# A change to a kernel

A Trainium2 kernel in raw Bass. Each change is traced through the code before it is run; then its result is given, and at the end why.

## The inputs

The reference program's inputs, by name, type and shape:

~~~text
x: float32 [2, 512, 512]
ctx_1024: float32 [2, 1024, 256]
mask_BxS2_bf1: bool [2, 1024]
L0_attn_Wq: float32 [512, 2048]
L0_attn_Wk: float32 [512, 2048]
L0_attn_Wv: float32 [512, 2048]
L0_attn_Wo: float32 [2048, 512]
L0_xattn_Wq: float32 [512, 2048]
L0_xattn_Wk: float32 [256, 2048]
L0_xattn_Wv: float32 [256, 2048]
L0_xattn_Wo: float32 [2048, 512]
L0_xattn_gq: float32 [128]
L0_xattn_gk: float32 [128]
L0_ffn_gate_up_proj: float32 [4, 512, 1024]
L0_ffn_down_proj: float32 [4, 512, 512]
L1_attn_W_K: float32 [16, 128, 512]
L1_attn_W_Q: float32 [16, 128, 512]
L1_attn_W_V: float32 [16, 128, 512]
L1_attn_W_O: float32 [512, 2048]
L1_xattn_Wq: float32 [512, 2048]
L1_xattn_Wk: float32 [256, 1024]
L1_xattn_Wv: float32 [256, 1024]
L1_xattn_Wo: float32 [2048, 512]
L1_ffn_w_gate: float32 [1408, 512]
L1_ffn_w_up: float32 [1408, 512]
L1_ffn_w_down: float32 [512, 1408]
L1_ffn_up_reorder_index: int32 [512]
L1_ffn_down_reorder_index: int32 [1408]
~~~

## The kernel

This version passes the check below. Parts that the changes do not touch are left out, as marked.

~~~python
import numpy as np
import concourse.bass as bass
from concourse import mybir
from contextlib import ExitStack
F32, BF16, U8, I32 = mybir.dt.float32, mybir.dt.bfloat16, mybir.dt.uint8, mybir.dt.int32
ALU = mybir.AluOpType
ACT = mybir.ActivationFunctionType
AX = mybir.AxisListType
B, S, D, H, HD, SC, DC = 2, 512, 512, 16, 128, 1024, 256
P = 128
TOK = B * S
UNITS = B * H
QT = S // P
NT = TOK // P
XC, CC = D // P, DC // P
NEG = -1.0e30
EPS = 1e-5
ISQ = float(1.0 / np.sqrt(HD))
CREDIT = 8
LAG = 3
class Layer:
# ... lines 22 to 27 stand in the diff
        return 2 * (n // 4) + (n % 2 if self.gqa else n % 4 // 2)
    def batch(self, n):
        return n % 4 // 2 if self.gqa else n % 2
    def kvslot(self, n):
        return n // 2 % 2 if self.gqa else n % 2
    def new_kv(self, n):
        return not self.gqa or n % 2 == 0
    def jobs(self, n, qt):
        if not -1 <= n < UNITS - 1:
            return []
        if self.rms:
            plan = [[("K", 0)], [("KN", 0), ("K", 1)], [("KN", 1), ("Q", 0)], [("QN", 0), ("V", 0), ("V", 1)]]
        elif self.halves == 2:
            plan = [[("K", 0)], [("K", 1)], [("Q", 0)], [("V", 0), ("V", 1)]]
            if not self.new_kv(n + 1):
                plan = [[], [("Q", 0)], [], []]
        else:
            plan = [[("Q", 0)], [("K", 0)], [], [("V", 0)]]
        return plan[qt]
    def width(self, qt):
        return P * (qt + 1) if self.causal else self.kv
    def split_plan(self, n, qt):
        if n // 4 >= H // 2 - 1:
            return None, []
        if self.causal:
            if n % 4 in (1, 3):
                return n % 4 // 2, {2: [("kv", 0), ("kv", 1)], 3: [("q", 0), ("q", 1)]}.get(qt, [])
        elif n % 4 in (2, 3):
            j = n % 4 - 2
            if self.gqa and j == 1:
                return j, {0: [("q", 0)], 1: [("q", 1)]}.get(qt, [])
            return j, {0: [("kv", 0), ("q", 0)], 1: [("kv", 1)], 2: [("q", 1)]}.get(qt, [])
        return None, []
    def job_list(self, n):
        return [j for qt in range(QT) for j in self.jobs(n, qt)]
    def before(self, n, qt=0, kinds=("K", "KN", "Q", "QN", "V")):
        return (sum(j[0] in kinds for m in range(-1, n) for j in self.job_list(m))
                + sum(j[0] in kinds for q in range(qt) for j in self.jobs(n, q)))
LAYERS = [Layer("self0", S, XC, causal=True, rope=True), Layer("cross0", SC, CC, rms=True, unrolled=True),
          Layer("self1", S, XC, causal=True), Layer("cross1", SC, CC, gqa=True, masked=True)]
FFN_I, E = 512, 4
FI = 1408
IT = FI // P
STAGES = ["self0", "cross0", "ffn0", "self1", "cross1", "ffn1"]
FP8_MAX = 448.0
BY_ACT = ("K", "Q", "V")
def build(nc, a, out, kept):
    ctx = ExitStack()
    with ctx:
        def sb(name, shape, dt, where=ctx):
            return where.enter_context(nc.sbuf_tensor(name, shape, dt))
        sem = lambda name: ctx.enter_context(nc.semaphore(name))
        xf = sb("xf", [P, NT, D], F32)
        xT = [sb(f"xT_{s}", [P, XC, TOK], BF16) for s in ("hi", "lo")]
        cT = [sb(f"cT_{s}", [P, CC, B * SC], BF16) for s in ("hi", "lo")]
        oT = [sb(f"oT_{s}", [P, H, TOK], BF16) for s in ("hi", "lo")]
        raw_q = sb("raw_q", [P, 2, 512], F32)
        raw_kv = sb("raw_kv", [P, 2, 1024], F32)
        wq = [sb(f"wq_{s}", [P, 2, XC, HD], BF16) for s in ("hi", "lo")]
        wkv = [sb(f"wkv_{s}", [P, 2, 2 * XC * HD], BF16) for s in ("hi", "lo")]
        ident = sb("ident", [P, P], F32)
        idb = sb("idb", [P, P], BF16)
        causal_bias = sb("causal_bias", [P, 512], BF16)
        stat = sb("stat", [P, NT, 6], F32)
        mv = sb("mv", [P, NT, 2], F32)
        rstd = sb("rstd", [P, NT], F32)
        half_neg = sb("half_neg", [P, QT], F32)
        ones = sb("ones", [P, P], F32)
        idx = sb("idx", [P, IT], I32)
        q_max, q_inv, q_up, q_scale = (sb(x, [P, 48], F32) for x in ("q_max", "q_inv", "q_up", "q_scale"))
        nb = sb("nb", [P, 2], F32)
        rs = sb("rs", [P, 2], F32)
        ri = sb("ri", [P, 2], F32)
        ps = ctx.enter_context(nc.psum_tensor("ps", [P, 8, 512], F32))
        S_BANK, O_BANK, M_BANK = 0, 4, 6
        w_in = [sem("w_in0"), sem("w_in1")]
        x_in, const_in, const_ok = sem("x_in"), sem("const_in"), sem("const_ok")
        w_split = sem("w_split")
        pool_seq, dve_seq = sem("pool_seq"), sem("dve_seq")
        job_mm, job_hi, job_lo = sem("job_mm"), sem("job_hi"), sem("job_lo")
        sq_ok, k_log, k_norm, q_norm = sem("sq_ok"), sem("k_log"), sem("k_norm"), sem("q_norm")
# ... lines 109 to 115 stand in the diff
        w_hi, rope_mul, max_neg = sem("w_hi"), sem("rope_mul"), sem("max_neg")
        gu_in, d_in = [sem("gu_in0"), sem("gu_in1")], [sem("d_in0"), sem("d_in1")]
        gu_hi, d_hi, gate_lo, up_lo, d_lo = (sem(x) for x in ("gu_hi", "d_hi", "gate_lo", "up_lo", "d_lo"))
        gu_mm, silu_ok, prod_ok, inter_hi, inter_lo = (sem(x) for x in ("gu_mm", "silu_ok", "prod_ok", "inter_hi", "inter_lo"))
        idx_in, q_a, q_s, q_ok, s_kept, s_in, wt_in, row_y = (
            sem(x) for x in ("idx_in", "q_a", "q_s", "q_ok", "s_kept", "s_in", "wt_in", "row_y"))
        wd_in, q_kept = [sem("wd_in0"), sem("wd_in1")], [sem(f"q_kept{i}") for i in range(4)]
        x_amax, x_scaled, qx_ok, qx_mm, qx_T = (sem(x) for x in ("x_amax", "x_scaled", "qx_ok", "qx_mm", "qx_T"))
        t_amax, t_scaled, t_sum, qt_ok, qt_mm, qt_T = (sem(x) for x in ("t_amax", "t_scaled", "t_sum", "qt_ok", "qt_mm", "qt_T"))
        fg_mm, fu_mm, g_ok, u_ok, fs_ok, fy_ok = (sem(x) for x in ("fg_mm", "fu_mm", "g_ok", "u_ok", "fs_ok", "fy_ok"))
        idb_ok = sem("idb_ok")
        row_in = [sem(f"row_in{i}") for i in range(11)]
        by_name = {L.name: L for L in LAYERS}
        names = STAGES
        stages = [by_name.get(n) for n in names]
        ledger, c = [], dict(job=0, hi=0, lo=CREDIT, sq=0, nrm=0, rope=0, s=0, u=0, whi=0, split=0, win0=0, win1=0, ln=0, seq=0)
        for L in stages:
            if L is None:
                ledger.append(dict(c))
                c["ln"] += NT
                continue
            if L.name == "cross0":
                c["split"] += 4; c["whi"] += 4; c["win0"] += 32; c["win1"] += 32
            ledger.append(dict(c))
            c["job"] += L.before(UNITS + 1)
            c["hi"] += L.before(UNITS + 1, kinds=BY_ACT)
            c["lo"] += L.before(UNITS + 1)
            if L.rms:
                c["sq"] += L.before(UNITS + 1, kinds=("K", "Q"))
                c["nrm"] += L.before(UNITS + 1, kinds=("KN", "QN"))
            if L.rope:
                c["rope"] += L.before(UNITS + 1, kinds=("K", "Q"))
            c["s"] += UNITS * QT
            c["u"] += UNITS
            c["split"] += 2 * H
            c["whi"] += (3 * H // 2 if L.gqa else 2 * H) + H
            c["win0"] += 16 * (2 * H // 2) + 16 * (H // 2)
            c["win1"] += 16 * ((1 if L.gqa else 2) * H // 2) + 16 * (H // 2)
            c["ln"] += NT
        def units(engine, unit, L):
            if L.unrolled:
                for n in range(UNITS):
                    unit(n, None)
                return
            unit(0, None)
            with engine.Fori(0, 7) as it:
                for i in range(4):
                    unit(1 + i, it)
            for n in range(UNITS - 3, UNITS):
                unit(n, None)
        def at(f, n, it):
            return f(n) if it is None else it * (f(n + 4) - f(n)) + f(n)
        def behind(n, qt, k):
            return n + (qt - k) // QT, (qt - k) % QT
        def token_cols(li, t):
            b, e = t // 4, t % 4
            if stages[li] is not None and stages[li].causal:
# ... lines 173 to 175 left out
        for li, L in enumerate(stages):
# ... lines 177 to 205 left out
            if L is None:
# ... lines 207 to 213 left out
            if L.rope:
# ... lines 215 to 227 left out
            m["ph"] = sb(f"ph{li}", [P, 2, L.kv], BF16, s)
            m["pl"] = sb(f"pl{li}", [P, 2, L.kv], BF16, s)
            m["wo"] = [sb(f"wo{li}_{k}", [P, H, D], BF16, s) for k in hl]
            tail = [t[:, H // 2:, :].rearrange("p h n -> p (h n)") for t in m["wo"]]
            m["pT"] = [t[:, 0:QT * L.kt * P].rearrange("p (i k q) -> p i k q", i=QT, k=L.kt) for t in tail]
            if L.causal:
                m["wy"], m["wr"] = sb(f"wy{li}", [P, (6 if L.rope else 11) * D], F32, s), sb(f"wr{li}", [P, 4 * D], BF16, s)
# ... lines 235 to 266 left out
        def _(sp):
# ... lines 268 to 284 left out
            for li, L in enumerate(stages):
                if names[li] == "ffn0":
                    m = mem[li]
                    sp.wait_ge(o_mm, ledger[li]["u"])
                    for e in range(E):
                        if e == 1:
                            sp.wait_ge(y_mm, ledger[li]["ln"])
                        if e >= 2:
                            sp.wait_ge(gate_lo, e - 1)
                            sp.wait_ge(up_lo, e - 1)
                        sp.dma_start(m["raw_gu"][e % 2], a["gu"][e]).then_inc(gu_in[e % 2], 16)
                        if e >= 2:
                            sp.wait_ge(d_lo, e - 1)
                        sp.dma_start(m["raw_d"][e % 2], a["down"][e]).then_inc(d_in[e % 2], 16)
                    continue
                if names[li] == "ffn1":
                    continue
                c, base = ledger[li], ledger[li]["split"]
                if L.rope:
                    sp.dma_start(mem[li]["cos"][:, :], a["cos"]).then_inc(const_in, 16)
                    sp.dma_start(mem[li]["sin"][:, :], a["sin"]).then_inc(const_in, 16)
                if L.name == "cross0":
                    for k in range(4):
                        sp.wait_ge(w_split, base - 4 + k - 1)
                        sp.dma_start(raw_kv[:, k % 2, :], a["ctxT"][:, k, :]).then_inc(w_in[k % 2], 16)
                cols = 2 * L.chunks * HD
                def qkv(g, j, free):
                    if free is not None:
                        sp.wait_ge(w_split, free)
                    sp.dma_start(raw_q[:, j, :], a["wq" + L.name][bass.ds(2 * g + j, 1), :, :].rearrange("o p n -> p (o n)")).then_inc(w_in[j], 16)
                    if not L.gqa:
                        sp.dma_start(raw_kv[:, j, 0:cols], a["wkv" + L.name][bass.ds(2 * g + j, 1), :, :].rearrange("o p n -> p (o n)")).then_inc(w_in[j], 16)
                    elif j == 0:
                        sp.dma_start(raw_kv[:, j, 0:cols], a["wkv" + L.name][bass.ds(g, 1), :, :].rearrange("o p n -> p (o n)")).then_inc(w_in[j], 16)
                for j in range(2):
                    qkv(0, j, None if li == 0 else base + j - 1)
                if L.rms:
                    sp.wait_ge(ln_x, NT * li)
                    sp.dma_start(mem[li]["g"][:, :], a["gqk"]).then_inc(const_in, 16)
                if L.masked:
                    sp.wait_ge(ln_x, NT * li)
                    sp.dma_start(mem[li]["m8"][:, :, :], a["mask"].partition_broadcast(P)).then_inc(const_in, 16)
                    sp.wait_ge(q_a, len(ITEMS))
                    sp.dma_start(kept["s"].rearrange("(c p) -> p c", p=P), q_scale[:, 0:X_COL], allow_slow_non_contiguous=True).then_inc(s_kept, 16)
                def wo(h):
                    j = h % 2
                    sp.wait_ge(w_split, base + H + h - 1)
                    sp.dma_start(raw_q[:, j, :], a["wo" + L.name][h:h + 1, :, :].rearrange("o p n -> p (o n)")).then_inc(w_in[j], 16)
# ... lines 333 to 347 stand in the diff
                        sp.wait_ge(w_split, at(lambda n: base + 2 * (n // 4) + j + 1, n, it))
                        pair = at(lambda n: n // 4 + 1, n, it)
                        qkv(pair, j, None)
                    if n == UNITS - 3:
                        wo(0)
                        wo(1)
                    for qt in range(QT):
                        if n or qt:
                            transposed(*((n, it, qt - 1) if qt else (n - 1, it, QT - 1)))
                        k = QT * (n - UNITS + 3) + qt - 2
                        if 0 <= k < 6:
                            wo(k + 2)
                units(sp, unit, L)
                transposed(UNITS - 1, None, QT - 1)
                wo(8)
                wo(9)
                for k in EARLY.get(L.name, ()):
                    keep(k)
                if L.rms:
                    sp.wait_ge(o_mm, c["u"] + UNITS)
                    sp.wait_ge(p_lo, c["s"] + QT * UNITS)
                    load_down(11)
                    load_down(12)
                for h in range(10, H):
                    wo(h)
                    if L.rms and h in (11, 12):
                        keep(h)
                        load_down(h + 2)
                for k in LATER.get(L.name, ())[2 if L.rms else 0:]:
                    keep(k)
                if L.masked:
                    sp.wait_ge(job_mm, c["job"] + L.before(UNITS + 1))
                    for i in range(4):
                        sp.wait_ge(q_kept[i], 16 * sum(kept_slot(k) == i for k in range(len(ITEMS))))
                    for ch in range(2 * XC + IT):
                        sp.dma_start_transpose(*turned(ch)).then_inc(wt_in, 16)
                    sp.wait_ge(s_kept, 16)
                    sp.wait_ge(o_mm, c["u"] + UNITS)
                    sp.wait_ge(p_lo, c["s"] + QT * UNITS)
                    sp.dma_start(mem[names.index("ffn1")]["sB"][:, :], kept["s"].partition_broadcast(P)).then_inc(s_in, 16)
            sp.wait_ge(ln_x, NT * len(stages))
            sp.dma_start(out.rearrange("b (p e) d -> p b e d", e=4), xf[:, :, :]).then_inc(out_ok, 16)
            sp.wait_ge(out_ok, 16)
        @block.gpsimd
        def _(pool):
            nseq = [0]
            def own(ins):
# ... lines 395 to 452 left out
            for li, L in enumerate(stages):
# ... lines 454 to 459 left out
                if L is not None and L.rms:
                    pool.wait_ge(const_in, 48)
                    nc.gpsimd.tensor_tensor(m["gg"][:, :], m["g"][:, 0:1], m["g"][:, 1:2], ALU.mult).then_inc(const_ok, 1)
                if L is not None and L.masked:
# ... lines 464 to 494 left out
                def rope(n, it, qt, jobs):
                    for x, (kind, _) in enumerate(jobs):
# ... lines 497 to 503 left out
                        pool.wait_ge(rope_mul, at(lambda n: c["rope"] + 2 * (n + 1) + r + 1, n, it))
# ... lines 505 to 510 left out
                def unit(n, it):
                    for qt in range(QT):
                        if L.rope:
                            rope(n, it, qt, L.jobs(n, qt))
# ... lines 515 to 523 left out
                        k = QT * (n - UNITS + 3) + qt - 1
                        if 0 <= k < 8:
                            split_wo(k)
                for qt in range(QT):
                    if L.rope:
                        rope(-1, None, qt, L.jobs(-1, qt))
# ... lines 530 to 532 left out
                if L.causal:
                    pool.wait_ge(idx_in, 16)
                    for k in range(0, 11) if L.rope else range(15, 26):
                        gather(k)
                pool.wait_ge(o_mm, c["u"] + UNITS)
# ... lines 538 to 540 left out
                pieces = range(0) if following is None else range(0 if following.rms else 4, 6)
# ... lines 542 to 549 left out
        def _(act):
# ... lines 551 to 573 left out
            for li, L in enumerate(stages):
                c, m = ledger[li], mem[li]
                if L is not None and li:
# ... lines 577 to 635 left out
                def job_parts(n, it, qt, jobs):
                    b, u = L.batch(n + 1), n + 1
                    for x, (kind, half) in enumerate(jobs):
                        if kind not in BY_ACT:
                            continue
                        bank = ps[:, M_BANK + (L.before(n, qt) + x) % 2, :]
                        act.wait_ge(job_mm, at(lambda n: c["job"] + L.before(n, qt) + x + 1, n, it))
                        if kind == "V":
                            nc.scalar.activation(m["v"][0][:, L.kvslot(u), 4 * half:4 * half + 4, :], bank.rearrange("p (t d) -> p t d", d=HD), ACT.Copy).then_inc(job_hi, 1)
                        elif L.rope:
                            r = ("Q", "K").index(kind)
                            nc.scalar.activation(m["swap"][0:64, r, :], bank[64:128, :], ACT.Copy)
                            nc.scalar.activation(m["swap"][64:128, r, :], bank[0:64, :], ACT.Copy).then_inc(job_hi, 1)
                        else:
                            if L.rms:
                                nc.scalar.activation(m["sq"][:, :], bank, ACT.Square).then_inc(sq_ok, 1)
                            if kind == "Q":
                                nc.scalar.activation(m["q"][0][:, u % 2, :], bank, ACT.Copy).then_inc(job_hi, 1)
                            else:
                                o = m["k"][0][:, L.kvslot(u), half * 512:half * 512 + 512]
                                if L.rms:
                                    nc.scalar.activation(o, bank, ACT.Copy, scale=m["gg"][:, 0:1]).then_inc(job_hi, 1)
                                else:
                                    nc.scalar.activation(o, bank, ACT.Copy).then_inc(job_hi, 1)
                def key_norms(n, it, qt, jobs):
                    for x, (kind, half) in enumerate(jobs):
                        if (kind, half) == ("KN", 1):
                            act.wait_ge(job_lo, at(lambda n: c["lo"] + L.before(n, qt) + x + 1, n, it))
                            r = m["rk"][:, (n + 1) % 2, :]
                            nc.scalar.activation(r, r, ACT.Ln).then_inc(k_log, 1)
                            act.wait_ge(k_log, at(lambda n: n + 2, n, it))
                            nc.scalar.activation(r, r, ACT.Exp, scale=-0.5).then_inc(k_norm, 1)
                def rotated(n, it, qt, jobs):
                    for kind, _ in jobs:
                        if kind in ("K", "Q"):
                            r = ("Q", "K").index(kind)
                            act.wait_ge(rope_sum, at(lambda n: c["rope"] + 2 * (n + 1) + r + 1, n, it))
                            nc.scalar.activation(m[kind.lower()][0][:, (n + 1) % 2, :], m["rot"][:, r, :], ACT.Copy).then_inc(rope_hi, 1)
                def heads_out(n, it):
                    pb = L.batch(n)
                    act.wait_ge(o_mm, at(lambda n: c["u"] + n + 1, n, it))
                    o = oT[0][:, bass.ds(at(L.head, n, it), 1), pb * S:(pb + 1) * S]
                    src = ps[:, O_BANK + n % 2, :].rearrange("p (o n) -> p o n", o=1)
                    if L.masked:
                        nc.scalar.activation(o, src, ACT.Copy, scale=m["any"][:, pb:pb + 1]).then_inc(o_hi, 1)
                    else:
                        nc.scalar.activation(o, src, ACT.Copy).then_inc(o_hi, 1)
                def rounded(n, it, qt):
# ... lines 684 to 695 stand in the diff
                        if L.rms:
# ... lines 697 to 702 stand in the diff
                        if L.rope and qt > 0:
                            rotated(n, it, qt - 1, L.jobs(n, qt - 1))
                        if L.rms:
                            key_norms(n, it, qt, L.jobs(n, qt))
                if L.rms:
                    act.wait_ge(const_ok, 5)
                if L.masked:
                    act.wait_ge(const_ok, 7)
                for qt in range(QT):
                    job_parts(-1, None, qt, L.jobs(-1, qt))
                    if L.rope:
                        rotated(-1, None, qt, L.jobs(-1, qt))
# ... lines 715 to 721 stand in the diff
                    scaled_weights(k)
                heads_out(UNITS - 1, None)
                for k in LATER.get(L.name, ()):
                    scaled_weights(k)
                if stages[li + 1] is None and names[li + 1] == "ffn1":
                    for t in range(NT):
                        scaled_x(mem[li + 1], t)
                        if t >= 4:
                            turned_x(mem[li + 1], t - 4)
                else:
                    for t in range(NT):
                        x_part(li + 1, NT * (li + 1) + t, t, t)
        @block.vector
        def _(dve):
            nseq = [0]
            def own(ins):
                nseq[0] += 1
                ins.then_inc(dve_seq, 1)
                dve.wait_ge(dve_seq, nseq[0])
            dve.sem_inc(job_lo, CREDIT)
            dve.sem_inc(s_max, CREDIT)
            dve.sem_inc(o_lo, CREDIT)
            def x_part(li, n, t, bank):
                dve.wait_ge(x_hi, n + 1)
                sl = token_cols(li, t)
                nc.vector.tensor_tensor(xT[1][:, :, sl], ps[:, bank, :].rearrange("p (c n) -> p c n", c=XC), xT[0][:, :, sl], ALU.subtract).then_inc(x_lo, 1)
            for t in range(NT):
                x_part(0, t, t, t)
            def quantise(k):
                (kind, i), y = ITEMS[k], item_buffers(k)[0]
                if kind == "gu":
                    dve.wait_ge(row_in[local(k)], 16 * (1 if k < 11 or local(k) >= 11 else 2))
                else:
                    dve.wait_ge(wd_in[i % 2], 16 * (i // 2 + 1))
                scales(column(k), y).then_inc(q_a, 1)
            def round_item(k):
                y, M, q = item_buffers(k)
                dve.wait_ge(q_s, k + 1)
                steps(M)
                own(nc.vector.scalar_tensor_tensor(out=y, in0=M, scalar=HALF_UP, in1=y, op0=ALU.max, op1=ALU.add))
                if local(k) >= (1 if ITEMS[k][0] == "d" else 4):
                    dve.wait_ge(q_kept[kept_slot(k)], kept_count(k))
                nc.vector.scalar_tensor_tensor(out=q, in0=M, scalar=HALF_UP, in1=y, op0=ALU.max, op1=ALU.subtract, reverse1=True).then_inc(q_ok, 1)
            def quantise_run(ks):
                for k in ks:
                    if k == ks[0]:
                        quantise(k)
# ... lines 769 to 787 left out
            for li, L in enumerate(stages):
# ... lines 789 to 886 left out
                def job_parts(n, it, qt, jobs, kinds=("K", "KN", "Q", "QN", "V")):
                    u = n + 1
                    for x, (kind, half) in enumerate(jobs):
# ... lines 890 to 904 left out
                        elif L.rope:
# ... lines 906 to 908 left out
                            nc.vector.tensor_tensor(m["q"][1][:, u % 2, :], bank, m["q"][0][:, u % 2, :], ALU.subtract).then_inc(job_lo, 1)
                        else:
                            o, hi = (m["k"][k][:, L.kvslot(u), half * 512:half * 512 + 512] for k in (1, 0))
                            if L.rms:
                                nc.vector.scalar_tensor_tensor(out=o, in0=bank, scalar=m["gg"][:, 0:1], in1=hi, op0=ALU.mult, op1=ALU.subtract).then_inc(job_lo, 1)
                            else:
                                nc.vector.tensor_tensor(o, bank, hi, ALU.subtract).then_inc(job_lo, 1)
                def rotated(n, it, qt, jobs):
                    for kind, _ in jobs:
                        if kind in ("K", "Q"):
                            r = ("Q", "K").index(kind)
                            dve.wait_ge(rope_hi, at(lambda n: c["rope"] + 2 * (n + 1) + r + 1, n, it))
                            o, hi = (m[kind.lower()][k][:, (n + 1) % 2, :] for k in (1, 0))
                            nc.vector.tensor_tensor(o, m["rot"][:, r, :], hi, ALU.subtract).then_inc(rope_lo, 1)
                def heads_out(n, it):
                    pb = L.batch(n)
                    dve.wait_ge(o_hi, at(lambda n: c["u"] + n + 1, n, it))
                    o, hi = (oT[k][:, bass.ds(at(L.head, n, it), 1), pb * S:(pb + 1) * S] for k in (1, 0))
                    src = ps[:, O_BANK + n % 2, :].rearrange("p (o n) -> p o n", o=1)
                    if L.masked:
                        nc.vector.scalar_tensor_tensor(out=o, in0=src, scalar=m["any"][:, pb:pb + 1], in1=hi, op0=ALU.mult, op1=ALU.subtract).then_inc(o_lo, 1)
                    else:
                        nc.vector.tensor_tensor(o, src, hi, ALU.subtract).then_inc(o_lo, 1)
                def scores(n, it, qt):
                    w = L.width(qt)
                    dve.wait_ge(s_mm, at(lambda n: c["s"] + QT * n + qt + 1, n, it))
                    if behind(n, qt, 2)[0] >= 0:
                        dve.wait_ge(p_lo, at(lambda n: c["s"] + QT * n + qt - 1, n, it))
                    if L.rms and qt == 0:
                        dve.wait_ge(k_norm, at(lambda n: n + 1, n, it))
                        dve.wait_ge(q_norm, at(lambda n: n + 1, n, it))
                    dve.nop(nofuse=True)
                    bank = ps[:, S_BANK + 2 * (qt % 2):S_BANK + 2 * (qt % 2) + L.halves, :].rearrange("p a n -> p (a n)")[:, 0:w]
                    kw = dict(out=m["p"][:, qt % 2, 0:w], in0=bank, scalar=3.0e38, op1=ALU.min, accum_out=nb[:, qt % 2:qt % 2 + 1])
                    if L.rms:
                        kw.update(scalar=-3.0e38, op1=ALU.max, accum_out=m["mx"][:, qt % 2:qt % 2 + 1])
                    if L.causal:
                        ins = nc.vector.tensor_tensor_reduce(in1=causal_bias[:, 512 - w:512], scale=-ISQ, op0=ALU.add, **kw)
                    elif L.masked:
                        ins = nc.vector.tensor_tensor_reduce(in1=m["mb"][:, L.batch(n), :], scale=-ISQ, op0=ALU.add, **kw)
                    else:
                        ins = nc.vector.tensor_tensor_reduce(in1=m["rk"][:, n % 2, :], scale=m["nq"][:, n % 2, qt:qt + 1], op0=ALU.mult, **kw)
                    ins.then_inc(s_max, 1)
                def inverse(n, it, qt):
                    dve.wait_ge(p_exp, at(lambda n: c["s"] + QT * n + qt + 1, n, it))
                    nc.vector.reciprocal(ri[:, qt % 2:qt % 2 + 1], rs[:, qt % 2:qt % 2 + 1]).then_inc(r_inv, 1)
                def remainder(n, it, qt):
# ... lines 956 to 962 stand in the diff
                                                   in1=m["ph"][:, qt % 2, 0:w], op0=ALU.mult, op1=ALU.subtract).then_inc(p_lo, 1)
# ... lines 964 to 975 stand in the diff
                        if L.rope and qt > 0:
                            rotated(n, it, qt - 1, L.jobs(n, qt - 1))
                if L.rope:
                    dve.wait_ge(const_in, 32)
                    dve.wait_ge(const_ok, 2)
                if L.rms:
                    dve.wait_ge(const_ok, 5)
                if L.masked:
                    dve.wait_ge(const_in, 64)
                    nc.vector.tensor_reduce(m["any"][:, :], m["m8"][:, :, :], AX.X, ALU.max).then_inc(const_ok, 1)
                    dve.wait_ge(const_ok, 7)
                for qt in range(QT):
                    job_parts(-1, None, qt, L.jobs(-1, qt))
# ... lines 989 to 995 stand in the diff
                quantise_run(LATER.get(L.name, ()))
                last_attention = names[li + 1] == "ffn1"
                for k in range(NT + 3):
                    if k < NT:
                        residual(k)
                    if 0 <= k - 1 < NT:
                        normalise(k - 1)
                        if last_attention:
                            dve.wait_ge(ln_x, c["ln"] + k)
                            scales(X_COL + k - 1, xf[:, k - 1, :]).then_inc(x_amax, 1)
                    if 0 <= k - 2 < NT and last_attention:
                        round_x(mem[li + 1], k - 2)
                    if 0 <= k - 3 < NT and not last_attention:
                        x_part(li + 1, NT * (li + 1) + k - 3, k - 3, k - 3)
        @block.tensor
        def _(pe):
            def three(o, l, r, first, last):
                nc.tensor.matmul(o, l(0), r(0), start=first, stop=False)
                nc.tensor.matmul(o, l(0), r(1), start=False, stop=False)
                return nc.tensor.matmul(o, l(1), r(0), start=False, stop=last)
            def turn_x(t, bank):
                for ch in range(XC):
                    last = nc.tensor.transpose(ps[:, bank, ch * P:ch * P + P], xf[:, t, ch * P:ch * P + P], ident[:, :])
                last.then_inc(x_mm, 1)
            def turn_qx(done, m, t):
                bank = t if t < 4 else 6 + t % 2
                pe.wait_ge(qx_ok, t + 1)
                pe.wait_ge(ln_var, done)
                if t >= 6:
                    pe.wait_ge(qx_T, t - 1)
                for ch in range(XC):
                    last = nc.tensor.transpose(ps[:, bank, :].bitcast(BF16)[:, ch * P:ch * P + P], m["xQ"][:, t % 2, ch * P:ch * P + P], idb[:, :])
                last.then_inc(qx_mm, 1)
            pe.wait_ge(const_ok, 4)
            pe.wait_ge(x_in, 16)
            for t in range(NT):
                turn_x(t, t)
            for li, L in enumerate(stages):
                c, m = ledger[li], mem[li]
                if names[li] == "ffn0":
                    pe.wait_ge(x_lo, c["ln"] + NT)
                    n = TOK // E
                    for e in range(E + 2):
                        if e < E:
                            pe.wait_ge(gate_lo, e + 1)
                            pe.wait_ge(up_lo, e + 1)
                            for i in range(4):
# ... lines 1043 to 1093 left out
                    turn_qx(c["ln"], m, 4)
                    turn_qx(c["ln"], m, 5)
                    product(0, 1)
                    product(1, 1)
                    turn_qx(c["ln"], m, 6)
                    turn_qx(c["ln"], m, 7)
                    for t in range(NT):
                        if t + 2 < NT:
                            product(0, t + 2)
                            product(1, t + 2)
                        turn_rows(t)
                        pe.wait_ge(qt_T, t + 1)
                        for i in range(IT):
                            last = nc.tensor.matmul(ps[:, 7, :], m["qtT"][:, t % 2, i, :], m["wdT"][i], start=i == 0, stop=i == IT - 1)
                        last.then_inc(y_mm, 1)
                    continue
                src = xT if L.chunks == XC else cT
                def job(n, it, qt, x, kind, half):
                    b, u = L.batch(n + 1), n + 1
                    bank = ps[:, M_BANK + (L.before(n, qt) + x) % 2, :]
                    pe.wait_ge(job_lo, at(lambda n: c["lo"] + L.before(n, qt) + x - 1, n, it))
                    if kind in ("Q", "K", "V"):
                        pe.wait_ge(w_split, at(lambda n: c["split"] + L.head(n + 1) + 1, n, it))
                    j = L.head(u) % 2
                    w = lambda part, seg, ch: wkv[part][:, j if not L.gqa else 0, (seg * L.chunks + ch) * HD:(seg * L.chunks + ch + 1) * HD]
                    span = S if L.chunks == XC else SC
                    if kind == "Q":
                        for ch in range(XC):
                            last = three(bank, lambda k: wq[k][:, j, ch, :], lambda k: xT[k][:, ch, b * S:(b + 1) * S], ch == 0, ch == XC - 1)
                    elif kind == "K":
                        o = b * span + half * 512
                        for ch in range(L.chunks):
                            last = three(bank, lambda k: w(k, 0, ch), lambda k: src[k][:, ch, o:o + 512], ch == 0, ch == L.chunks - 1)
                    elif kind == "V":
                        for t in range(4):
                            o = b * span + half * 512 + t * P
                            for ch in range(L.chunks):
                                last = three(bank[:, t * P:t * P + P], lambda k: src[k][:, ch, o:o + P], lambda k: w(k, 1, ch), ch == 0, ch == L.chunks - 1)
                    elif kind == "KN":
                        pe.wait_ge(sq_ok, at(lambda n: c["sq"] + 3 * (n + 1) + half + 1, n, it))
                        last = nc.tensor.matmul(bank, ones[:, :], m["sq"][:, :], start=True, stop=True)
                    elif kind == "QN":
                        pe.wait_ge(sq_ok, at(lambda n: c["sq"] + 3 * (n + 1) + 3, n, it))
                        for q in range(QT):
                            last = nc.tensor.matmul(bank[:, q:q + 1], m["sq"][:, q * P:q * P + P], ones[:, 0:1], start=True, stop=True)
                    last.then_inc(job_mm, 1)
                def weigh(n, it, qt):
# ... lines 1141 to 1147 stand in the diff
                    if qt == QT - 1:
                        last.then_inc(o_mm, 1)
                def unit(n, it):
                    for qt in range(QT):
                        if qt == 0:
                            pe.wait_ge(job_lo, at(lambda n: c["lo"] + L.before(n - 1, QT - 1), n, it))
                            if L.rope:
                                pe.wait_ge(rope_lo, at(lambda n: c["rope"] + 2 * (n + 1), n, it))
                        pe.wait_ge(s_max, at(lambda n: CREDIT + c["s"] + QT * n + qt - 1, n, it))
                        for half in range(L.halves):
                            w = P * (qt + 1) if L.causal else 512
                            last = three(ps[:, S_BANK + 2 * (qt % 2) + half, 0:w], lambda k: m["q"][k][:, n % 2, qt * P:qt * P + P],
                                         lambda k: m["k"][k][:, L.kvslot(n), half * 512:half * 512 + w], True, True)
                        last.then_inc(s_mm, 1)
                        if L.causal and qt == QT - 1 and n:
                            weigh(n - 1, it, QT - 1)
                        for x, (kind, half) in enumerate(L.jobs(n, qt)):
                            job(n, it, qt, x, kind, half)
                        bn, bq = behind(n, qt, LAG)
                        if bn >= 0 and not (L.causal and bq == QT - 1):
                            weigh(bn, it, bq)
                pe.wait_ge(x_lo, c["ln"] + NT)
                for qt in range(QT):
                    for x, (kind, half) in enumerate(L.jobs(-1, qt)):
                        job(-1, None, qt, x, kind, half)
                units(pe, unit, L)
                def project(t, h, first, last):
                    return three(ps[:, t, :], lambda k: oT[k][:, h, token_cols(li, t)], lambda k: m["wo"][k][:, h, :], first, last)
                pe.wait_ge(s_max, CREDIT + c["s"] + QT * UNITS)
                for h in range(8):
                    pe.wait_ge(w_split, c["split"] + H + h + 1)
                    for t in range(4):
                        project(t, h, h == 0, False)
                for qt in range(QT - LAG, QT):
                    weigh(UNITS - 1, None, qt)
                pe.wait_ge(job_lo, c["lo"] + L.before(UNITS + 1))
                for h in range(8):
                    for t in (6, 7):
                        project(t, h, h == 0, False)
                pe.wait_ge(o_lo, CREDIT + c["u"] + UNITS)
                for h in range(8):
                    for t in (4, 5):
                        project(t, h, h == 0, False)
                pe.wait_ge(w_split, c["split"] + 2 * H)
                for t in range(NT + 2):
                    if t < NT:
                        for h in range(8, H):
# ... lines 1195 to 1203 left out
def kernel(**inputs):
# ... lines 1205 to 1208 left out
    def heads(w, chunks, perm=None):
        w = _np.asarray(w).reshape(chunks, P, -1, HD)
        if perm is not None:
# ... lines 1212 to 1255 left out
~~~

## The check

Each version is built for the chip and then run in the instruction-level simulator with its race detector on. The run must end, and the outputs must be finite and agree with the reference within bounds. A version can fail by a data race, a semaphore race, a deadlock, NaN or inf, wrong values, a read of memory that it has not written, or a refusal by the build. The simulator fills memory that was never written with NaN and refuses most reads of bytes that still belong to an earlier tile. The race detector takes semaphore waits and drains, with what follows from them, as order. Queue order serves between TensorE's matmuls and transposes, except in the row-tile case below; on another engine it does not order a compute instruction's write after an earlier compute instruction's read, whatever the distance. It also counts as data races, when nothing orders them, two engines on one PSUM bank and 32-partition quadrant, reads included; two matmuls from different row tiles of one tiling mode into one bank and quadrant; and two Pool instructions in which different Q7 cores both read or both write the same 16 partitions, the cores being counted from each operand's start partition. A wait on an engine's compute instruction covers its earlier compute instructions. Most reads of SBUF or PSUM bytes last written under another tensor's name are refused, padding included.

## Change 1, to the kernel above

~~~diff
--- before.py
+++ after.py
@@ -22,6 +22,7 @@
     def __init__(self, name, kv, chunks, causal=False, rope=False, rms=False, gqa=False, masked=False, unrolled=False):
         self.name, self.kv, self.chunks = name, kv, chunks
         self.causal, self.rope, self.rms, self.gqa, self.masked, self.unrolled = causal, rope, rms, gqa, masked, unrolled
+        self.prompt = causal and not rope
         self.halves = kv // 512
         self.kt = kv // P
     def head(self, n):
@@ -109,7 +110,7 @@
         rope_sum, rope_hi, rope_lo = sem("rope_sum"), sem("rope_hi"), sem("rope_lo")
         s_mm, s_max, p_exp, r_inv, p_norm = sem("s_mm"), sem("s_max"), sem("p_exp"), sem("r_inv"), sem("p_norm")
         p_lo, o_mm, o_hi, o_lo = sem("p_lo"), sem("o_mm"), sem("o_hi"), sem("o_lo")
-        tr_in = [sem(f"tr_in{i}") for i in range(QT)]
+        tr_hi, tr_lo = [sem(f"tr_hi{i}") for i in range(QT)], [sem(f"tr_lo{i}") for i in range(QT)]
         y_mm, y_add, ln_var, ln_rstd, ln_x = sem("y_mm"), sem("y_add"), sem("ln_var"), sem("ln_rstd"), sem("ln_x")
         x_mm, x_hi, x_lo = sem("x_mm"), sem("x_hi"), sem("x_lo")
         out_ok = sem("out_ok")
@@ -333,15 +334,15 @@
                 def transposed(n, it, qt):
                     m, w = mem[li], L.width(qt)
                     count = lambda n: c["s"] + QT * n + qt + 1
-                    if L.causal and qt == QT - 1 and n:
+                    if L.causal and qt == QT - 1 and (n or it is not None and L.prompt):
                         sp.wait_ge(o_mm, at(lambda n: c["u"] + n, n, it))
                         sp.nop(nofuse=True)
                     sp.wait_ge(p_norm, at(count, n, it))
                     sp.nop(nofuse=True)
-                    sp.dma_start_transpose(m["pT"][0][:, qt, 0:w // P, :], m["ph"][:, qt % 2, 0:w]).then_inc(tr_in[qt], 16)
+                    sp.dma_start_transpose(m["pT"][0][:, qt, 0:w // P, :], m["ph"][:, qt % 2, 0:w]).then_inc(tr_hi[qt], 16)
                     sp.wait_ge(p_lo, at(count, n, it))
                     sp.nop(nofuse=True)
-                    sp.dma_start_transpose(m["pT"][1][:, qt, 0:w // P, :], m["pl"][:, qt % 2, 0:w]).then_inc(tr_in[qt], 16)
+                    sp.dma_start_transpose(m["pT"][1][:, qt, 0:w // P, :], m["pl"][:, qt % 2, 0:w]).then_inc(tr_lo[qt], 16)
                 def unit(n, it):
                     if n % 4 in (1, 2) and n // 4 < H // 2 - 1:
                         j = n % 4 - 1
@@ -684,12 +685,12 @@
                     w = L.width(qt)
                     bn, bq = behind(n, qt, 2)
                     if bn >= 0:
-                        act.wait_ge(tr_in[bq], at(lambda n: 32 * (c["u"] + behind(n, qt, 2)[0] + 1), n, it))
+                        act.wait_ge(tr_hi[bq], at(lambda n: 16 * (c["u"] + behind(n, qt, 2)[0] + 1), n, it))
                     act.wait_ge(r_inv, at(lambda n: c["s"] + QT * n + qt + 1, n, it))
                     nc.scalar.activation(m["ph"][:, qt % 2, 0:w], m["p"][:, qt % 2, 0:w], ACT.Copy, scale=ri[:, qt % 2:qt % 2 + 1]).then_inc(p_norm, 1)
                 def unit(n, it):
                     for qt in range(QT):
-                        if n or qt:
+                        if (n or qt) and not L.prompt:
                             rounded(*((n, it, qt - 1) if qt else (n - 1, it, QT - 1)))
                         act.wait_ge(s_max, at(lambda n: CREDIT + c["s"] + QT * n + qt + 1, n, it))
                         prob = m["p"][:, qt % 2, 0:L.width(qt)]
@@ -697,6 +698,8 @@
                             nc.scalar.activation(nb[:, qt % 2:qt % 2 + 1], m["mx"][:, qt % 2:qt % 2 + 1], ACT.Copy, scale=-1.0).then_inc(max_neg, 1)
                             act.wait_ge(max_neg, at(lambda n: QT * n + qt + 1, n, it))
                         nc.scalar.activation(prob, prob, ACT.Exp, scale=1.0 if L.rms else -1.0, bias=nb[:, qt % 2:qt % 2 + 1], accum_out=rs[:, qt % 2:qt % 2 + 1]).then_inc(p_exp, 1)
+                        if L.prompt:
+                            rounded(n, it, qt)
                         job_parts(n, it, qt, L.jobs(n, qt))
                         if qt == QT - 1 and n:
                             heads_out(n - 1, it)
@@ -715,7 +718,8 @@
                     if L.rms:
                         key_norms(-1, None, qt, L.jobs(-1, qt))
                 units(act, unit, L)
-                rounded(UNITS - 1, None, QT - 1)
+                if not L.prompt:
+                    rounded(UNITS - 1, None, QT - 1)
                 if L.name in EARLY:
                     act.wait_ge(p_lo, c["s"] + QT * UNITS)
                 for k in EARLY.get(L.name, ()):
@@ -956,7 +960,7 @@
                     w = L.width(qt)
                     bn, bq = behind(n, qt, 2)
                     if bn >= 0:
-                        dve.wait_ge(tr_in[bq], at(lambda n: 32 * (c["u"] + behind(n, qt, 2)[0] + 1), n, it))
+                        dve.wait_ge(tr_lo[bq], at(lambda n: 16 * (c["u"] + behind(n, qt, 2)[0] + 1), n, it))
                     dve.wait_ge(p_norm, at(lambda n: c["s"] + QT * n + qt + 1, n, it))
                     dve.nop(nofuse=True)
                     nc.vector.scalar_tensor_tensor(out=m["pl"][:, qt % 2, 0:w], in0=m["p"][:, qt % 2, 0:w], scalar=ri[:, qt % 2:qt % 2 + 1],
@@ -964,12 +968,14 @@
                 def unit(n, it):
                     for qt in range(QT):
                         prior = (n, it, qt - 1) if qt else (n - 1, it, QT - 1)
-                        if n or qt:
+                        if (n or qt) and not L.prompt:
                             inverse(*prior)
                         scores(n, it, qt)
                         job_parts(n, it, qt, L.jobs(n, qt), ("QN",))
                         if n or qt:
                             remainder(*prior)
+                        if L.prompt:
+                            inverse(n, it, qt)
                         job_parts(n, it, qt, L.jobs(n, qt), ("K", "KN", "Q", "V"))
                         if qt == QT - 1 and n:
                             heads_out(n - 1, it)
@@ -989,7 +995,8 @@
                     if L.rope:
                         rotated(-1, None, qt, L.jobs(-1, qt))
                 units(dve, unit, L)
-                inverse(UNITS - 1, None, QT - 1)
+                if not L.prompt:
+                    inverse(UNITS - 1, None, QT - 1)
                 remainder(UNITS - 1, None, QT - 1)
                 quantise_run(EARLY.get(L.name, ()))
                 heads_out(UNITS - 1, None)
@@ -1141,7 +1148,8 @@
                     if qt == 0:
                         pe.wait_ge(job_lo, at(lambda n: c["lo"] + L.before(n), n, it))
                         pe.wait_ge(o_lo, at(lambda n: CREDIT + c["u"] + n - 1, n, it))
-                    pe.wait_ge(tr_in[qt], at(lambda n: 32 * (c["u"] + n + 1), n, it))
+                    pe.wait_ge(tr_hi[qt], at(lambda n: 16 * (c["u"] + n + 1), n, it))
+                    pe.wait_ge(tr_lo[qt], at(lambda n: 16 * (c["u"] + n + 1), n, it))
                     v, blocks = L.kvslot(n), L.width(qt) // P
                     for kt in range(blocks):
                         last = three(ps[:, O_BANK + n % 2, qt * P:qt * P + P], lambda k: m["v"][k][:, v, kt, :], lambda k: m["pT"][k][:, qt, kt, :], kt == 0, kt == blocks - 1)
~~~

### Trace

**Step 1. The hunks in order.**
- `Layer.__init__` gains `self.prompt = causal and not rope`, which is true for `self1` only.
- The `tr_in[4]` semaphores become `tr_hi[4]` and `tr_lo[4]`.
- SP `transposed`: the `o_mm` wait also applies at n == 0 inside the loop for prompt layers. The hi transpose increments `tr_hi[qt]` and the lo transpose increments `tr_lo[qt]`, 16 each.
- ACT `rounded`: its wait becomes `tr_hi[bq]` at 16 per unit. In the prompt layer `rounded(n, it, qt)` runs right after the Exp of the same qt instead of one step later, and the trailing call goes.
- DVE `remainder`: its wait becomes `tr_lo[bq]`. In the prompt layer `inverse(n, it, qt)` runs after `remainder(*prior)`, and the trailing call goes.
- PE `weigh` waits on both semaphores.
- Buffers concerned: `ph`, `pl`, `p`, `ri`, `rs`, `nb`, `pT`. No shape changes.

**Step 2. Semaphore counts.** Each unit adds 16 to `tr_hi[qt]` and 16 to `tr_lo[qt]`. For `self1`, c["u"] = 64 (`self0` and `cross0`, 32 units each). Unit 0 brings each to 16*65, and the `weigh` wait is `16 * (c["u"] + n + 1)` = 16*65. In the loop `at` adds 64 per trip, which is four units. ACT at n=1, qt=0: `behind` gives (0,2), so `tr_hi[2]` >= 16*65. At n=0, qt 0 and 1, bn = -1 and no wait is made. The counts agree.

**Step 3. Can a later transpose fill an earlier wait?** The Trainium skill warns that two DMAs in flight on one semaphore can pass a wait early. hi(n+1,0) is issued after `p_norm` of (n+1,0). ACT's `rounded(n,2)`, earlier on that queue, waited for `tr_hi[0]` of unit n. For qt=1 the wait is in `rounded(n,3)`, for qt=2 in `rounded(n+1,0)`, for qt=3 in `rounded(n+1,1)`; each precedes the next increment. For lo, `remainder(n,2)` waits `tr_lo[0]` of n, and so on round. Hi and lo no longer share a count. At a layer boundary, PE's last `weigh` calls waited for both, and the next layer's `s_mm` follows them in PE order. No wait is ambiguous.

**Step 4. Does ACT now overwrite `ph` under a DVE read?** The old 32-count implied that lo had been issued, hence that `remainder(qt-2)` had finished reading `ph[qt%2]`. The new wait covers only the hi DMA. The other wait in `rounded` is `r_inv` at (n,qt). Prompt DVE order: scores(qt), remainder(qt-1), inverse(qt). So inverse(qt) follows remainder(qt-2), and a wait on it covers earlier DVE instructions. In non-prompt layers, inverse(qt) is issued in step qt+1, after remainder(qt-1) in step qt. `act.wait_ge(r_inv, ...)` closes both.

**Step 5. `pl`.** remainder(qt) writes `pl[qt%2]`, whose reader is lo(qt-2). `dve.wait_ge(tr_lo[bq], ...)` covers exactly that DMA. Its read of `ph` follows `p_norm`.

**Step 6. The small columns and `p`.** The Trainium skill says a same-engine read after write needs a semaphore on these engines.
- ACT Exp(qt) writes `p` and `rounded(qt)` now reads it next on the same queue. The path is Exp → `p_exp` → DVE `inverse` → `r_inv` → ACT. It is ordered.
- `inverse(qt)` writes `ri[qt%2]`. ACT's read was rounded(qt-2), covered by `p_norm` in remainder(qt-2). DVE's own read was remainder(qt-2), covered by the `p_lo` wait in `scores(n, it, qt)`: count `QT * n + qt - 1` includes (n,qt-2), and scores precedes inverse.
- remainder(qt-1) reads `ri` written by DVE inverse(qt-1): its `p_norm` wait descends from `r_inv`.
- Exp(qt) writes `rs[qt%2]` after inverse(qt-2) read it: ACT's `r_inv` wait of qt-2 covers this.
- scores(qt) writes `nb` and `p` after `p_lo` of qt-2, which follows `p_norm` and so Exp of qt-2.

**Step 7. Can hi or lo overwrite `pT` before PE reads it?** PE's causal placement: weigh(n-1,1) in step (n,0), weigh(n-1,2) in (n,1), weigh(n-1,3) then weigh(n,0) in (n,3) after `s_mm`. hi(n,0) needs `s_mm(n,0)`, after weigh(n-1,0). hi(n,1) needs `s_mm(n,1)`, after weigh(n-1,1). hi(n,2) needs `s_mm(n,2)`, after weigh(n-1,2).

hi(n,3) descends only from `s_mm(n,3)`, issued before weigh(n-1,3). In the old order `rounded(n,3)` came after ACT's `heads_out(n-1)`, which waited for `o_mm`; the prompt order loses that. The `o_mm` wait on SP is therefore essential in every unit after unit 0. For n=4, the call comes from unit(1, it=1) as `transposed(0, it, 3)`. The old condition skipped it since n is 0; the new one takes `it is not None and L.prompt` and waits for 64 + 4, meaning units 0 to 3 done. With it=0 the value is 64, already met. Unit 31: `transposed(31, None, 3)` waits 64 + 31. lo(n,3) follows on SP. For `self0` the condition is unchanged there and its `rounded(n,3)` still follows `heads_out(n-1)`.

**Step 8. Deadlock.** Prompt, step (n,qt):
- ACT blocks on `r_inv(n,qt)`. DVE must pass remainder(qt-1), which needs `p_norm(qt-1)`, given in ACT's previous step, and lo(qt-3), which needs p_lo(qt-3) from an earlier DVE step. Then inverse needs `p_exp(qt)`, already issued by ACT.
- ACT also needs hi(qt-2). SP before it has lo(qt-3), already produced.
- SP blocks at hi(n,3) until weigh(n-1,3) on PE (n,3). That needs hi/lo(n-1,3): lo(n-1,3) comes from remainder(n-1,3) in DVE step (n,0). SP passed these earlier.
- weigh(n,0) in (n,3) needs lo(n,0), from remainder(n,0) in DVE (n,1).
- ACT then reaches `heads_out(n-1)`, needing `o_mm` from PE (n,3), which needs only `s_max(n,1)`, the earlier transposes, and job credits two jobs back.
- DVE `scores(n+1,0)` needs p_lo(n,2), from DVE step (n,3).

At n=0, remainder(0,0) and remainder(0,1) skip `tr_lo`; nothing is circular. At the end, inverse(31,3) and rounded(31,3) lie inside the last unit, and remainder(31,3) waits for hi-side `p_norm` and `tr_lo[1]`, both available. Each count is produced once per step, so the removed trailing calls leave 128 increments of `r_inv` and `p_norm`.

**Step 9. The rest.** PSUM: neither moved call touches PSUM, and `heads_out` keeps its o_mm → o_hi → o_lo chain. All transposes stay on the SP stream, so the skill's warning about two transposing streams does not arise. Four semaphores are added, with roughly a hundred declared in print, out of the 256 on the core, of which some are reserved. Pool's pacing lines (515 to 523) are left out; no verdict rests on them.

**Step 10. Forecast.** No fault survived. The riskiest access is the hi transpose into `pT[0][:, 3]` in the prompt layer, now freed from ACT's `heads_out`; `sp.wait_ge(o_mm, at(lambda n: c["u"] + n, n, it))` under the widened condition closes it, including n=0 in the loop. Next is ACT's write of `ph` without the lo count, closed by `r_inv`. A pass is expected.

Verdict before the run: it passes the check (chance of passing: 88 in 100).

### Result

The version passed the check. It also gave the right result on a Trainium2 chip.

## Why change 1 passed

A near version failed with a data race:

~~~text
RaceCondition: Single-core race (core 0)
WRITE(wo3_hi) without proper synchronization with prior op READ(wo3_hi) which is PE instruction #11915, but this WRITE is only synchronized with PE instructions through #11912. The current op is SDMA packets on HWDGE queue of SP (qSPDynamicHW) engines 0,1,2,3,4,5,6,7,8,9,10,11,12,13,14,15 (#692 on engine 0).
Prior Instruction I-21654 :  PE Matmult out=[dt.float32@ps_set+2944:[[4096, 128], [1, 128]]] in=[dt.bfloat16@wo3_hi_set+5632:[[8192, 128], [1, 128]], dt.bfloat16@v3_lo_set+512:[[1024, 128], [1, 128]]] start_tensor_calc=False stop_tensor_calc=False tile_size=(128, 128) tile_position=(0, 0) 
[cut]
~~~

From that version to this one:

~~~diff
--- before.py
+++ after.py
@@ -335,5 +335,5 @@
                     m, w = mem[li], L.width(qt)
                     count = lambda n: c["s"] + QT * n + qt + 1
-                    if L.causal and qt == QT - 1 and n:
+                    if L.causal and qt == QT - 1 and (n or it is not None and L.prompt):
                         sp.wait_ge(o_mm, at(lambda n: c["u"] + n, n, it))
                         sp.nop(nofuse=True)
~~~

The weakest place is the hi transpose into `m["pT"][0][:, 3]` of `self1`, which lives in the upper half of `wo3_hi`. Its previous reader is `weigh(n - 1, it, QT - 1)`, issued on PE after `s_mm` of (n,3). In the old order `rounded(n,3)` followed `heads_out(n - 1, it)` on ACT, so `p_norm` carried the `o_mm` wait. The prompt order rounds before `heads_out`, so SP itself must wait.

The near version tested only `n`. Inside the loop, `transposed(0, it, 3)` serves units 4, 8 and so on, and there it skipped the wait. The message fits: offset 5632 is 4096 + 3*512, which is qt 3, block 0; output 2944 is bank 5, column 384, so an odd unit; the operand pair `v3_lo` and `wo3_hi` is the third matmul of `three`. The write was ordered only through #11912, likely the last score matmul before `weigh`, as #11915 would be the third after it.

With `it is not None and L.prompt`, unit 4 waits for 64 + 4. The rule comes from the message: the DMA write must be synchronized with the prior PE read. In `self0` the old ACT order still protects the same lines.

The trace in hindsight. The forecast was right. Step 7 decided it: it found that `hi(n,3) descends only from s_mm(n,3), issued before weigh(n-1,3)`, named the lost `heads_out` path, and computed 68 for unit 4 in the loop, the very place where the near version raced. Recounted: `c["u"]` is 64, the printed semaphores number 104 after the change, and `r_inv` gets 32*4 = 128 increments in `self1`. One phrase is too narrow: Step 8 says that PE's `o_mm` `needs only` `s_max(n,1)`, the earlier transposes and job credits, but the Q and K jobs that PE passes in steps (n,0) and (n,1) also wait for `w_split`; the pass shows that no deadlock follows. Step 9 set aside Pool's left-out pacing lines without guessing at them; the pass settles for the simulator that they cause no deadlock, and the correct chip result is reported separately.

To carry over. When work on one engine is moved ahead of a wait that also ordered a later DMA write, check that the DMA's queue takes over that wait, or still gets its order through another semaphore it waits on, for every unit, including index 0 inside a hardware loop, where 0 does not always mean the first unit.
